# Second Hadamard stage of the down-projection weight in layer zero: rounded split on Pool and float32r matmuls in place of one fp32 matmul

A Trainium2 kernel in raw Bass, reviewed for correctness before it was run.

## The reference

~~~python
import numpy as np
import jax
import jax.numpy as jnp
def _softmax(x, axis=-1):
    return jax.nn.softmax(x, axis=axis)
def _gelu(x):
    return jax.nn.gelu(x, approximate=True)
def _silu(x):
    return jax.nn.silu(x)
def _sigmoid(x):
    return jax.nn.sigmoid(x)
def _layernorm(x, axis=-1, eps=1e-05):
    m = jnp.mean(x, axis=axis, keepdims=True)
    v = jnp.var(x, axis=axis, keepdims=True)
    return (x - m) / jnp.sqrt(v + eps)
def _scatter_add(tgt, idx, src, axis=0):
    return tgt.at[idx].add(src)
def _segment_sum(src, seg, n):
    return jax.ops.segment_sum(src, seg, n)
kernel_name = 'mk_prb_d2_jaxref_r4_535290'
def setup_inputs(seed: int=0):
    np.random.seed(seed)
    _w = jnp.asarray
    def _L0_attn_setup():
        import jax, jax.numpy as jnp
        import numpy as np
        D_MODEL = 512
        SSM_RANK = 8
        FFN_RANK = D_MODEL // 64
        EPS = 1e-05
        def _layernorm(x, gamma, beta):
            mu = jnp.mean(x, axis=-1, keepdims=True)
            var = jnp.var(x, axis=-1, keepdims=True)
            return (x - mu) * jax.lax.rsqrt(var + EPS) * gamma + beta
        def _ssm_scan(u, decay):
            a = jnp.broadcast_to(decay, u.shape)
            def combine(e1, e2):
                a1, b1 = e1
                a2, b2 = e2
                return (a1 * a2, a2 * b1 + b2)
            _, h = jax.lax.associative_scan(combine, (a, u), axis=1)
            return h
        key = jax.random.key(seed)
        ks = jax.random.split(key, 10)
        d, r, rf = (D_MODEL, SSM_RANK, FFN_RANK)
        sc = 0.01
        return {'x': jax.random.normal(ks[0], (4, 1024, d), dtype=jnp.float32), 'ln_gamma': jnp.ones((d,), jnp.float32), 'ln_beta': jnp.zeros((d,), jnp.float32), 'W_in': jax.random.normal(ks[1], (d, r), jnp.float32) * (1.0 / np.sqrt(d)), 'b_in': jnp.zeros((r,), jnp.float32), 'decay_logit': jax.random.normal(ks[2], (r,), jnp.float32), 'W_out': jax.random.normal(ks[3], (r, d), jnp.float32) * (1.0 / np.sqrt(r)), 'b_out': jnp.zeros((d,), jnp.float32), 'D_skip': jax.random.normal(ks[4], (d,), jnp.float32) * 0.1, 'W_down': jax.random.normal(ks[5], (d, rf), jnp.float32) * sc, 'b_down': jnp.zeros((rf,), jnp.float32), 'W_up': jax.random.normal(ks[6], (rf, d), jnp.float32) * sc, 'b_up': jnp.zeros((d,), jnp.float32)}
    _L0_attn_in = _L0_attn_setup()
    def _L0_ffn_setup():
        import jax, jax.numpy as jnp
        import numpy as np
        B, S, D, H = (4, 512, 512, 2048)
        def fwht(x):
            orig_shape = x.shape
            n = orig_shape[-1]
            x = x.reshape(-1, n)
            h = 1
            while h < n:
                xb = x.reshape(-1, n // (2 * h), 2, h)
                a = xb[:, :, 0, :]
                b = xb[:, :, 1, :]
                x = jnp.stack([a + b, a - b], axis=2).reshape(-1, n)
                h *= 2
            scale = jnp.asarray(1.0 / np.sqrt(n), dtype=x.dtype)
            return (x * scale).reshape(orig_shape)
        key = jax.random.key(seed)
        kx, k1, k2, k3 = jax.random.split(key, 4)
        x = jax.random.normal(kx, (B, S, D), dtype=jnp.float32)
        W1 = jax.random.normal(k1, (H, D), dtype=jnp.float32) * (1.0 / np.sqrt(D))
        W2 = jax.random.normal(k2, (D, H), dtype=jnp.float32) * (1.0 / np.sqrt(H))
        W3 = jax.random.normal(k3, (H, D), dtype=jnp.float32) * (1.0 / np.sqrt(D))
        return {'x': x, 'W1': W1, 'W2': W2, 'W3': W3}
    _L0_ffn_in = _L0_ffn_setup()
    def _L1_attn_setup():
        import jax, jax.numpy as jnp
        import numpy as np
        D_MODEL = 512
        N_HEADS = 16
        HEAD_DIM = D_MODEL // N_HEADS
        key = jax.random.key(seed)
        ks = jax.random.split(key, 5)
        b, l, d = (2, 512, D_MODEL)
        x = jax.random.normal(ks[0], (b, l, d), dtype=jnp.float32)
        s_qkv = 1.0 / np.sqrt(d)
        W_qkv = jax.random.uniform(ks[1], (3 * d, d), dtype=jnp.float32, minval=-s_qkv, maxval=s_qkv)
        b_qkv = jax.random.uniform(ks[2], (3 * d,), dtype=jnp.float32, minval=-s_qkv, maxval=s_qkv)
        W_out = jax.random.uniform(ks[3], (d, d), dtype=jnp.float32, minval=-s_qkv, maxval=s_qkv)
        b_out = jax.random.uniform(ks[4], (d,), dtype=jnp.float32, minval=-s_qkv, maxval=s_qkv)
        return {'x': x, 'W_qkv': W_qkv, 'b_qkv': b_qkv, 'W_out': W_out, 'b_out': b_out}
    _L1_attn_in = _L1_attn_setup()
    def _L1_ffn_setup():
        import jax, jax.numpy as jnp
        import numpy as np
        def _sparsify_2to4(h):
            B, S, I = h.shape
            g = h.reshape(B, S, I // 4, 4)
            a = jnp.abs(g)
            _, idx = jax.lax.top_k(a, 2)
            pos = jnp.arange(4)
            mask = (pos == idx[..., 0:1]) | (pos == idx[..., 1:2])
            return (g * mask.astype(g.dtype)).reshape(B, S, I)
        key = jax.random.key(seed)
        k1, k2, k3, k4 = jax.random.split(key, 4)
        B, S, H, I = (4, 512, 512, 2048)
        x = jax.random.normal(k1, (B, S, H), dtype=jnp.float32)
        w_gate = jax.random.normal(k2, (H, I), dtype=jnp.float32) / np.sqrt(H)
        w_up = jax.random.normal(k3, (H, I), dtype=jnp.float32) / np.sqrt(H)
        w_down = jax.random.normal(k4, (I, H), dtype=jnp.float32) / np.sqrt(I)
        return {'x': x, 'w_gate': w_gate, 'w_up': w_up, 'w_down': w_down}
    _L1_ffn_in = _L1_ffn_setup()
    _d = {'L0_attn_x': _L0_attn_in['x'], 'L0_attn_ln_gamma': _L0_attn_in['ln_gamma'], 'L0_attn_ln_beta': _L0_attn_in['ln_beta'], 'L0_attn_W_in': _L0_attn_in['W_in'], 'L0_attn_b_in': _L0_attn_in['b_in'], 'L0_attn_decay_logit': _L0_attn_in['decay_logit'], 'L0_attn_W_out': _L0_attn_in['W_out'], 'L0_attn_b_out': _L0_attn_in['b_out'], 'L0_attn_D_skip': _L0_attn_in['D_skip'], 'L0_attn_W_down': _L0_attn_in['W_down'], 'L0_attn_b_down': _L0_attn_in['b_down'], 'L0_attn_W_up': _L0_attn_in['W_up'], 'L0_attn_b_up': _L0_attn_in['b_up'], 'L0_ffn_W1': _L0_ffn_in['W1'], 'L0_ffn_W2': _L0_ffn_in['W2'], 'L0_ffn_W3': _L0_ffn_in['W3'], 'L1_attn_W_qkv': _L1_attn_in['W_qkv'], 'L1_attn_b_qkv': _L1_attn_in['b_qkv'], 'L1_attn_W_out': _L1_attn_in['W_out'], 'L1_attn_b_out': _L1_attn_in['b_out'], 'L1_ffn_w_gate': _L1_ffn_in['w_gate'], 'L1_ffn_w_up': _L1_ffn_in['w_up'], 'L1_ffn_w_down': _L1_ffn_in['w_down']}
    _x0 = _d['L0_attn_x']
    _d['L0_attn_x'] = jax.random.normal(jax.random.fold_in(jax.random.key(seed), 1), (2, 1024, 512), dtype=_x0.dtype)
    del _x0
    return _d
def reference(L0_attn_x, L0_attn_ln_gamma, L0_attn_ln_beta, L0_attn_W_in, L0_attn_b_in, L0_attn_decay_logit, L0_attn_W_out, L0_attn_b_out, L0_attn_D_skip, L0_attn_W_down, L0_attn_b_down, L0_attn_W_up, L0_attn_b_up, L0_ffn_W1, L0_ffn_W2, L0_ffn_W3, L1_attn_W_qkv, L1_attn_b_qkv, L1_attn_W_out, L1_attn_b_out, L1_ffn_w_gate, L1_ffn_w_up, L1_ffn_w_down):
    def _L0_attn_ref(x, ln_gamma, ln_beta, W_in, b_in, decay_logit, W_out, b_out, D_skip, W_down, b_down, W_up, b_up):
        import jax, jax.numpy as jnp
        import numpy as np
        D_MODEL = 512
        SSM_RANK = 8
        FFN_RANK = D_MODEL // 64
        EPS = 1e-05
        def _layernorm(x, gamma, beta):
            mu = jnp.mean(x, axis=-1, keepdims=True)
            var = jnp.var(x, axis=-1, keepdims=True)
            return (x - mu) * jax.lax.rsqrt(var + EPS) * gamma + beta
        def _ssm_scan(u, decay):
            a = jnp.broadcast_to(decay, u.shape)
            def combine(e1, e2):
                a1, b1 = e1
                a2, b2 = e2
                return (a1 * a2, a2 * b1 + b2)
            _, h = jax.lax.associative_scan(combine, (a, u), axis=1)
            return h
        xn = _layernorm(x, ln_gamma, ln_beta)
        u = jnp.einsum('bsd,dr->bsr', xn, W_in) + b_in
        decay = jax.nn.sigmoid(decay_logit)
        h = _ssm_scan(u, decay)
        x_ar = jnp.einsum('bsr,rd->bsd', h, W_out) + b_out + xn * D_skip
        x = x + x_ar
        xn2 = _layernorm(x, ln_gamma, ln_beta)
        hf = jax.nn.relu(jnp.einsum('bsd,dr->bsr', xn2, W_down) + b_down)
        x_ffn = jnp.einsum('bsr,rd->bsd', hf, W_up) + b_up
        return x + x_ffn
    def _L0_ffn_ref(x, W1, W2, W3):
        import jax, jax.numpy as jnp
        import numpy as np
        B, S, D, H = (4, 512, 512, 2048)
        def fwht(x):
            orig_shape = x.shape
            n = orig_shape[-1]
            x = x.reshape(-1, n)
            h = 1
            while h < n:
                xb = x.reshape(-1, n // (2 * h), 2, h)
                a = xb[:, :, 0, :]
                b = xb[:, :, 1, :]
                x = jnp.stack([a + b, a - b], axis=2).reshape(-1, n)
                h *= 2
            scale = jnp.asarray(1.0 / np.sqrt(n), dtype=x.dtype)
            return (x * scale).reshape(orig_shape)
        up_gate = jnp.einsum('bsd,hd->bsh', x, W1)
        up_lin = jnp.einsum('bsd,hd->bsh', x, W3)
        hidden = jax.nn.silu(up_gate) * up_lin
        hidden = fwht(hidden)
        out = jnp.einsum('bsh,dh->bsd', hidden, W2)
        return out
    def _L1_attn_ref(x, W_qkv, b_qkv, W_out, b_out):
        import jax, jax.numpy as jnp
        import numpy as np
        D_MODEL = 512
        N_HEADS = 16
        HEAD_DIM = D_MODEL // N_HEADS
        b, l, d = x.shape
        h, e = (N_HEADS, HEAD_DIM)
        qkv = x @ W_qkv.T + b_qkv
        q, k, v = jnp.split(qkv, 3, axis=-1)
        q = q.reshape(b, l, h, e)
        k = k.reshape(b, l, h, e)
        v = v.reshape(b, l, h, e)
        scale = 1.0 / jnp.sqrt(jnp.float32(e))
        scores = jnp.einsum('bqhe,bkhe->bhqk', q, k) * scale
        causal = jnp.tril(jnp.ones((l, l), dtype=bool))
        scores = jnp.where(causal[None, None], scores, -jnp.inf)
        attn = jax.nn.softmax(scores, axis=-1)
        out = jnp.einsum('bhqk,bkhe->bqhe', attn, v)
        out = out.reshape(b, l, d)
        out = out @ W_out.T + b_out
        return out
    def _L1_ffn_ref(x, w_gate, w_up, w_down):
        import jax, jax.numpy as jnp
        import numpy as np
        def _sparsify_2to4(h):
            B, S, I = h.shape
            g = h.reshape(B, S, I // 4, 4)
            a = jnp.abs(g)
            _, idx = jax.lax.top_k(a, 2)
            pos = jnp.arange(4)
            mask = (pos == idx[..., 0:1]) | (pos == idx[..., 1:2])
            return (g * mask.astype(g.dtype)).reshape(B, S, I)
        h = jax.nn.silu(jnp.einsum('bsh,hi->bsi', x, w_gate)) * jnp.einsum('bsh,hi->bsi', x, w_up)
        h_sparse = _sparsify_2to4(h)
        return jnp.einsum('bsi,ih->bsh', h_sparse, w_down)
    x = L0_attn_x
    xn = _layernorm(x, axis=-1)
    x = x + _L0_attn_ref(xn, L0_attn_ln_gamma, L0_attn_ln_beta, L0_attn_W_in, L0_attn_b_in, L0_attn_decay_logit, L0_attn_W_out, L0_attn_b_out, L0_attn_D_skip, L0_attn_W_down, L0_attn_b_down, L0_attn_W_up, L0_attn_b_up) + _L0_ffn_ref(xn, L0_ffn_W1, L0_ffn_W2, L0_ffn_W3)
    xn = _layernorm(x, axis=-1)
    x = x + _L1_attn_ref(xn, L1_attn_W_qkv, L1_attn_b_qkv, L1_attn_W_out, L1_attn_b_out) + _L1_ffn_ref(xn, L1_ffn_w_gate, L1_ffn_w_up, L1_ffn_w_down)
    return x
_drawn_inputs = setup_inputs
def setup_inputs(seed=0):
    import zlib
    import numpy as np
    out = dict(_drawn_inputs(seed))
    spreads = {'L0_attn_ln_gamma': (1.0, 0.2),
     'L0_attn_ln_beta': (0.0, 0.1),
     'L0_attn_b_in': (0.0, 0.1),
     'L0_attn_b_out': (0.0, 0.1),
     'L0_attn_b_down': (0.0, 0.8),
     'L0_attn_b_up': (0.0, 0.1)}
    factors = {'L0_attn_W_down': 8.0, 'L0_attn_W_up': 8.0, 'L1_attn_b_qkv': 8.0, 'L1_attn_b_out': 5.973}
    for name, (base, spread) in spreads.items():
        noise = np.random.default_rng([zlib.crc32(name.encode()), seed]).standard_normal(out[name].shape)
        drawn = base * np.exp(spread * noise) if base else spread * noise
        out[name] = jnp.asarray(drawn.astype(out[name].dtype))
    for name, factor in factors.items():
        out[name] = (out[name] * factor).astype(out[name].dtype)
    return out
~~~

## The kernel before

This version passed the check below.

Parts that the change does not touch are left out, as marked.

~~~python
from contextlib import ExitStack
import concourse.bass as bass
from concourse import mybir
F32 = mybir.dt.float32
F32R = mybir.dt.float32r
BF16 = mybir.dt.bfloat16
ALU = mybir.AluOpType
ACT = mybir.ActivationFunctionType
AX_X = mybir.AxisListType.X
P = 128
B, S, D = 2, 1024, 512
T = B * S
NT = T // P
KD = D // P
HID = 2048
NC = 4
NG = HID // (NC * P)
W = 512
TT = T // W
HEADS, E = 16, 32
EPS = 1e-5
def alloc(nc, ctx):
    sems = []
    def sb(name, shape, dt=F32):
        return ctx.enter_context(nc.sbuf_tensor(name, shape, dt))
    def ps(name, shape, dt=F32):
        return ctx.enter_context(nc.psum_tensor(name, shape, dt))
    def sem(name):
        sems.append(nc.alloc_semaphore(name))
        return sems[-1]
    ctx.callback(lambda: sems and nc.clear_and_free_semaphores(sems))
    return sb, ps, sem
def phase(nc, program, *args):
    program(nc, *args)
    nc.all_engine_barrier()
class Tally:
    def __init__(self, sem):
        self.sem, self.n = sem, 0
    def up(self):
        self.n += 1
        return self.sem
def layer_zero(nc, t, ident, x_hi, x_lo, spare, half_turned, parked):
    R = 8
    NCH = HID // P
    UNITS = TT * NG
    J = W // P
    RING = 3
    FLAT = KD * P
    QUARTERS = 4
    Q = NT // QUARTERS
    SL = 4
    SR = NCH // SL
    FIRST = 4
    ROOT = float(1.0 / HID ** 0.5)
    with ExitStack() as ctx:
        sb, ps, named = alloc(nc, ctx)
        def sem(name):
            return named("z_" + name)
        res = sb("res0", [P, NT, D])
        gu_hi = sb("gu_hi", [P, NC, 2, KD, P], F32R)
        gu_lo = sb("gu_lo", [P, NC, 2, KD, P], F32R)
        raw = sb("raw", [P, RING, FLAT])
        n1_at = [0, nc.sbuf_base + 4 * NC * W, 0, 0]
        h_hi = sb("h_hi", [P, 2, NC, W], F32R)
        at = nc.sbuf_base
        n1_at[0] = at + 4 * NC * W
        sb("hid_slab", [P, 2 * NC * W])
        hid = nc.alloc_sbuf_tensor_at("hid", [P, 2, NC, W], F32, offset=at)
        h_lo = nc.alloc_sbuf_tensor_at("h_lo", [P, 2, NC, W], F32R, offset=at)
        n1_at[2] = nc.sbuf_base
        d_hi = sb("d_hi", [P, NC, D], F32R)
        n1_at[3] = nc.sbuf_base
        d_lo = sb("d_lo", [P, NC, D], F32R)
        n1 = [nc.alloc_sbuf_tensor_at(f"n1_{q}", [P, Q, D], F32, offset=n1_at[q]) for q in range(QUARTERS)]
        late = nc.sbuf_base
        sb("late_slab", [P, 2 * SR * D])
        homes = spare + [late, late + 4 * SR * D]
        rot = [nc.alloc_sbuf_tensor_at(f"rot{i}", [P, SR, D], F32, offset=homes[i]) for i in range(SL)]
        skip = nc.alloc_sbuf_tensor_at("skip", [P, D], F32, offset=late)
        wide = nc.alloc_sbuf_tensor_at("wide", [P, D], F32R, offset=late + 4 * D)
        up_w = nc.alloc_sbuf_tensor_at("up_w", [P, D], F32R, offset=late + 8 * D)
        low = nc.alloc_sbuf_tensor_at("low", [3 * R, W], F32, offset=late + 12 * D)
        stack = nc.alloc_sbuf_tensor_at("state_stack", [P, W], F32R, offset=late + 16 * D)
        tok = nc.alloc_sbuf_tensor_at("tok", [P, 2, D], F32, offset=late + 20 * D)
        mix = nc.alloc_sbuf_tensor_at("mix", [P, D], F32, offset=late + 28 * D)
        turn_w = sb("turn_w", [P, 2, P])
        stats = sb("stats", [P, NT, 6])
        mv = sb("mv", [P, NT, 2])
        var, sd, inv, t1 = (sb(n, [P, NT]) for n in ("z_var", "z_sd", "z_inv", "z_t1"))
        inv2, neg3 = (sb(n, [P, NT]) for n in ("inv2", "neg3"))
        inv1, neg1 = (sb(n, [P, NT]) for n in ("inv1", "neg1"))
        col = sb("col", [P, KD * (4 + 3 * R)])
        gamma, beta, dskip, b_out = (col[:, KD * i:KD * i + KD] for i in range(4))
        w_in, w_down, w_out_t = (col[:, KD * (4 + R * i):KD * (4 + R * i + R)].rearrange("p (k r) -> p k r", k=KD)
                                 for i in range(3))
        fold = sb("fold", [P, KD, 3 * R])
        shift_w = sb("shift_w", [P, KD, 2 * R])
        wide_t = sb("wide_t", [P, KD, R + 2])
        fold_r = sb("fold_r", [P, KD, 2, 3 * R], F32R)
        ones = sb("ones", [P, P])
        sums = sb("sums", [P, 4 * R])
        both = sb("both", [P, 2 * R])
        logit = sb("logit", [R, 1])
        decay = sb("decay", [R, 1])
        carry = sb("carry", [R, 1])
        low_p = sb("low_p", [P, NT, 3 * R])
        u_tok = sb("u_tok", [P, NT, R + 1])
        rest = sb("rest", [P, NT, R])
        tmp = sb("tmp", [P, NT, R])
        q_tok = sb("q_tok", [P, Q, R])
        hf = sb("hf", [P, Q, R + 1])
        q_w = sb("q_w", [P, R], F32R)
        p_gate = ps("p_gate", [P, 2, W])
        p_up = ps("p_up", [P, 2, W])
        p_out = ps("p_out", [P, 2, W])
        p_side = ps("p_side", [P, 2, W])
        eye_in, turn_in, const_in, rows_in = sem("eye_in"), sem("turn_in"), sem("const_in"), sem("rows_in")
        x_in = [sem(f"x_in{q}") for q in range(QUARTERS)]
        raw_in = [sem(f"raw_in{i}") for i in range(RING)]
        slice_in = [sem(f"slice_in{s}") for s in range(SL)]
        half_out = [sem(f"half_out{s}") for s in range(SL)]
        tok_in = [sem(f"tok_in{i}") for i in range(2)]
        res_out = [sem(f"res_out{q}") for q in range(QUARTERS)]
        var_done, sd_done, mean_neg, n1_done = sem("var_done"), sem("sd_done"), sem("mean_neg"), sem("n1_done")
        turned, x_round, x_split = sem("turned"), sem("x_round"), sem("x_split")
        pool_step, raw_split = sem("pool_step"), sem("raw_split")
        rot_done, rot_copied, tok_normed = sem("rot_done"), sem("rot_copied"), sem("tok_normed")
        d_turned, d_round, d_split = sem("d_turned"), sem("d_round"), sem("d_split")
        gate_done, up_done, silu_done, hid_done = sem("gate_done"), sem("up_done"), sem("silu_done"), sem("hid_done")
        hi_done, lo_done, out_done, added = sem("hi_done"), sem("lo_done"), sem("out_done"), sem("added")
        fold_done, low_done, low_copied = sem("fold_done"), sem("low_done"), sem("low_copied")
        low_turned, low_kept = sem("low_turned"), sem("low_kept")
        setup_done, sums_copied, wide_round, wide_split = (sem("setup_done"), sem("sums_copied"), sem("wide_round"),
                                                           sem("wide_split"))
        rows_done, up_round, up_split, decayed = sem("rows_done"), sem("up_round"), sem("up_split"), sem("decayed")
        u_ready, u_turned, u_copied, scanned = sem("u_ready"), sem("u_turned"), sem("u_copied"), sem("scanned")
        s_round, s_split, q_done, q_copied = sem("s_round"), sem("s_split"), sem("q_done"), sem("q_copied")
        wide_done, x2_done, tok_free = sem("wide_done"), sem("x2_done"), sem("tok_free")
        hf_done, hf_turned, hf_round, hf_split = sem("hf_done"), sem("hf_turned"), sem("hf_round"), sem("hf_split")
        widened, up_added = sem("widened"), sem("up_added")
        scale2, mean3 = sem("scale2"), sem("mean3")
        chain = sem("dve_chain")
        block = ctx.enter_context(nc.Block())
        def gu_item(g, c, j):
            return 12 * g + 2 * c + j
        def d_item(g, c):
            return 12 * g + 8 + c
        def landed(engine, k):
            engine.wait_ge(raw_in[k % RING], 16 * (k // RING + 1))
        def halves_before(u, c, j):
            n = 2 * c + j + 1
            return [divmod(n, 2)] if u == 0 and 2 <= n < 2 * SL else []
        def downs_before(u, c, j):
            return [(u // TT, c - 1 + j)] if u % TT == 1 and c in (1, 3) else []
        @block.sync
        def _(sp):
            xt = t["x"].rearrange("(n p) d -> p n d", p=P)
            w2c = t["w2t"].rearrange("(p c) d -> p c d", p=P)
            halves = half_turned.rearrange("c p d -> p c d")
            chunks = half_turned.rearrange("c (b a) d -> (c b) a d", a=NCH)
            rows = parked.rearrange("(n p) d -> p n d", p=P)
            def load_raw(k):
                if k >= RING:
# ... lines 164 to 166 left out
                    else:
                        sp.wait_ge(d_turned, NC * g + i - 8 + 1)
                g, i = divmod(k, 12)
                src = t["wgu0"][g, i // 2][:, i % 2].rearrange("p k m -> p (k m)") if i < 8 else chunks[:, NC * g + i - 8]
                sp.dma_start(raw[:, k % RING], src).then_inc(raw_in[k % RING], 16)
            def load_x(q):
                for h in range(2):
# ... lines 174 to 189 left out
            load_x(0)
            sp.dma_start(turn_w[:], t["turns"]).then_inc(turn_in, 16)
            load_slice(0)
            sp.dma_start(ident[:], t["eye"]).then_inc(eye_in, 16)
# ... lines 194 to 222 left out
            sp.wait_ge(up_split, 1)
            load_tok(0)
            load_tok(1)
            for k in range(12 + RING, 23):
                load_raw(k)
            for i in range(2, 4):
                load_tok(i)
            for k in range(23, 27):
                load_raw(k)
            for i in range(4, 10):
                load_tok(i)
            for k in range(27, 35):
                load_raw(k)
            for i in range(10, 12):
                load_tok(i)
            for k in range(35, 39):
                load_raw(k)
            for i in range(12, 16):
                load_tok(i)
            for k in range(39, 48):
                load_raw(k)
            for q in range(QUARTERS):
                store_res(q)
            for q in range(QUARTERS):
                sp.wait_ge(res_out[q], 32)
        @block.gpsimd
        def _(pool):
            step = Tally(pool_step)
            def split(k, hi, lo):
                landed(pool, k)
                pool.tensor_scalar(hi, raw[:, k % RING], 1.0, 0.0, ALU.mult, ALU.add).then_inc(step.up(), 1)
                pool.wait_ge(step.sem, step.n)
                pool.tensor_tensor(lo, raw[:, k % RING], hi.bitcast(F32), ALU.subtract).then_inc(raw_split, 1)
            def split_gu(g):
                for c in range(NC):
                    if g:
                        pool.wait_ge(up_done, NC * (TT * g - 1) + c + 1)
                    for j in range(2):
                        split(gu_item(g, c, j), gu_hi[:, c, j].rearrange("p k m -> p (k m)"),
                              gu_lo[:, c, j].rearrange("p k m -> p (k m)"))
            pool.memset(ones[:], 1.0).then_inc(step.up(), 1)
            pool.memset(u_tok[:], 1.0).then_inc(step.up(), 1)
            pool.memset(hf[:], 1.0).then_inc(step.up(), 1)
            split_gu(0)
            pool.wait_ge(const_in, 48)
            def by_col(v):
                return v.unsqueeze(2).to_broadcast([P, KD, R])
            pool.tensor_tensor(fold[:, :, 0:R], w_in, by_col(gamma), ALU.mult).then_inc(step.up(), 1)
            pool.tensor_tensor(fold[:, :, R:2 * R], w_down, by_col(gamma), ALU.mult).then_inc(step.up(), 1)
            pool.tensor_tensor(shift_w[:, :, 0:R], w_in, by_col(beta), ALU.mult).then_inc(step.up(), 1)
            pool.tensor_tensor(shift_w[:, :, R:2 * R], w_down, by_col(beta), ALU.mult).then_inc(step.up(), 1)
            pool.tensor_tensor(wide_t[:, :, R + 1], gamma, dskip, ALU.mult).then_inc(step.up(), 1)
            pool.tensor_tensor(wide_t[:, :, R], beta, dskip, ALU.mult).then_inc(step.up(), 1)
            pool.tensor_copy(wide_t[:, :, 0:R], w_out_t).then_inc(step.up(), 1)
            pool.wait_ge(step.sem, step.n)
            pool.tensor_tensor(wide_t[:, :, R], wide_t[:, :, R], b_out, ALU.add).then_inc(step.up(), 1)
            pool.tensor_tensor(fold[:, :, 2 * R:], fold[:, :, R:2 * R], by_col(wide_t[:, :, R + 1]),
                               ALU.mult).then_inc(step.up(), 1)
            pool.wait_ge(step.sem, step.n)
            pool.tensor_scalar(fold_r[:, :, 0], fold[:], 1.0, 0.0, ALU.mult, ALU.add).then_inc(step.up(), 1)
            pool.wait_ge(step.sem, step.n)
            pool.tensor_tensor(fold_r[:, :, 1], fold[:], fold_r[:, :, 0].bitcast(F32), ALU.subtract).then_inc(fold_done, 1)
            pool.wait_ge(half_out[2], 16)
            pool.wait_ge(half_out[3], 16)
            pool.memset(wide[:].bitcast(F32), 0.0).then_inc(rows_done, 1)
            pool.memset(up_w[:].bitcast(F32), 0.0).then_inc(rows_done, 1)
            pool.memset(stack[:].bitcast(F32), 0.0).then_inc(rows_done, 1)
            pool.memset(q_w[:].bitcast(F32), 0.0).then_inc(rows_done, 1)
            for g in range(1, NG):
                split_gu(g)
        @block.tensor
        def _(pe):
            def turn(q, k, bank):
                if k == 0:
                    pe.wait_ge(n1_done, Q * q + Q)
                for j in range(J):
                    mm = pe.transpose(bank[:, j * P:(j + 1) * P], n1[q][:, j, k * P:(k + 1) * P], ident[:, :])
                mm.then_inc(turned, 1)
            def turn_side(q, k):
                n = KD * (q - 1) + k
                if n >= 2:
                    pe.wait_ge(x_split, n + 3)
                turn(q, k, p_side[:, k % 2])
            def rotate(s, h):
                if h == 0:
                    pe.wait_ge(slice_in[s], 16)
                for i in range(2):
                    n = SR * s + 2 * h + i
                    if n >= 2:
                        pe.wait_ge(rot_copied, n - 1)
                    pe.matmul(p_out[:, i], turn_w[:, 0], rot[s][:, 2 * h + i], start=True, stop=True).then_inc(rot_done, 1)
            def turn_down(g, c):
                k = d_item(g, c)
                landed(pe, k)
                if c >= 2:
                    pe.wait_ge(d_split, NC * g + c - 1)
                elif g:
                    pe.wait_ge(added, J * (TT * g - 1) + c + 3)
                else:
                    pe.wait_ge(rot_copied, NCH)
                pe.matmul(p_out[:, c % 2], turn_w[:, 1], raw[:, k % RING], start=True, stop=True).then_inc(d_turned, 1)
            def low_rank(q):
                if q == 0:
                    pe.wait_ge(fold_done, 1)
                    pe.wait_ge(x_split, KD * QUARTERS)
                else:
                    pe.wait_ge(low_copied, q)
                o = p_side[0:3 * R, 0]
                for k in range(KD):
                    pe.matmul(o, fold_r[:, k, 0], x_hi[:, q, k], start=(k == 0), stop=False)
                    pe.matmul(o, fold_r[:, k, 0], x_lo[:, q, k], start=False, stop=False)
                    mm = pe.matmul(o, fold_r[:, k, 1], x_hi[:, q, k], start=False, stop=(k == KD - 1))
                mm.then_inc(low_done, 1)
            def turn_low(q):
                pe.wait_ge(low_copied, q + 1)
                if q:
                    pe.wait_ge(low_kept, q)
                for j in range(J):
                    mm = pe.transpose(p_side[:, 1, 3 * R * j:3 * R * (j + 1)], low[0:3 * R, j * P:(j + 1) * P],
                                      ident[0:3 * R, 0:3 * R])
                mm.then_inc(low_turned, 1)
            def set_up():
                pe.wait_ge(low_copied, QUARTERS)
                for k in range(KD):
                    pe.matmul(p_side[:, 0, 0:2 * R], ones[:, :], fold[:, k, 0:2 * R], start=(k == 0), stop=(k == KD - 1))
                for k in range(KD):
                    pe.matmul(p_side[:, 0, 2 * R:4 * R], ones[:, :], shift_w[:, k], start=(k == 0), stop=(k == KD - 1))
                for k in range(KD):
                    mm = pe.matmul(p_side[0:R + 1, 0, 64:64 + R], wide_t[:, k, 0:R + 1], fold[:, k, R:2 * R],
                                   start=(k == 0), stop=(k == KD - 1))
                mm.then_inc(setup_done, 1)
            def turn_wide():
                pe.wait_ge(low_kept, QUARTERS)
                for k in range(KD):
# ... lines 357 to 373 left out
            def output(u, j):
# ... lines 375 to 380 left out
                for c in range(NC):
                    pe.matmul(p_out[:, j % 2], h_hi[:, u % 2, c, rows], d_hi[:, c], start=(c == 0), stop=False)
                    pe.matmul(p_out[:, j % 2], h_hi[:, u % 2, c, rows], d_lo[:, c], start=False, stop=False)
                    mm = pe.matmul(p_out[:, j % 2], h_lo[:, u % 2, c, rows], d_hi[:, c], start=False, stop=(c == NC - 1))
                mm.then_inc(out_done, 1)
            def turn_u(q):
                if q == 0:
# ... lines 388 to 395 left out
            def widen(q, j):
# ... lines 397 to 410 left out
                pe.matmul(p_side[:, (j + 1) % 2], stack[0:64 + R + 1, j * P:(j + 1) * P], wide[0:64 + R + 1, :],
                          start=True, stop=True).then_inc(wide_done, 1)
            def turn_hf(q):
                pe.wait_ge(hf_done, q + 1)
# ... lines 415 to 418 left out
            def widen_up(q, j):
# ... lines 420 to 425 left out
                pe.matmul(p_side[:, j % 2], stack[0:64 + R + 1, j * P:(j + 1) * P], up_w[0:64 + R + 1, :],
                          start=True, stop=True).then_inc(widened, 1)
            def before_half(u, c, j):
                q, odd = divmod(u - FIRST, 2)
# ... lines 430 to 486 left out
            def turn_last(q, k, bank):
# ... lines 488 to 497 left out
                for j in range(J):
                    mm = pe.transpose(bank[:, j * P:(j + 1) * P], res[:, Q * q + j, k * P:(k + 1) * P], ident[:, :])
                mm.then_inc(turned, 1)
            tail = (p_gate[:, 0], p_gate[:, 1], p_up[:, 0], p_up[:, 1])
            pe.wait_ge(turn_in, 16)
# ... lines 503 to 530 left out
        def _(act):
# ... lines 532 to 550 left out
            def x_round_quarter(q, last):
                if q == 3 and not last:
                    act.wait_ge(half_out[0], 16)
                for k in range(KD):
                    act.wait_ge(turned, KD * (QUARTERS * last + q) + k + 1)
                    act.activation(x_hi[:, q, k], bank_of(q, k, last), ACT.Copy).then_inc(x_round, 1)
            def rot_copy(s, h):
                for i in range(2):
                    m = 2 * h + i
                    act.wait_ge(rot_done, SR * s + m + 1)
                    act.activation(rot[s][:, m], p_out[:, i], ACT.Copy).then_inc(rot_copied, 1)
            def down_round(g, c):
                act.wait_ge(d_turned, NC * g + c + 1)
                if g == 0:
                    act.wait_ge(turned, 3 * KD)
                act.activation(d_hi[:, c], p_out[:, c % 2], ACT.Copy, scale=ROOT).then_inc(d_round, 1)
            def low_copy(q):
                act.wait_ge(low_done, q + 1)
# ... lines 569 to 606 left out
            def silu(u, c):
                act.wait_ge(gate_done, NC * u + c + 1)
                if u == 1:
                    act.wait_ge(turned, KD)
                if u >= 2:
                    act.wait_ge(out_done, J * (u - 1))
                act.activation(hid[:, u % 2, c], p_gate[:, c % 2], ACT.Silu).then_inc(silu_done, 1)
            def hi(u, c):
                act.wait_ge(hid_done, NC * u + c + 1)
                if u == 1:
                    act.wait_ge(turned, 2 * KD)
                act.activation(h_hi[:, u % 2, c], hid[:, u % 2, c], ACT.Copy).then_inc(hi_done, 1)
            def quarter(q):
# ... lines 620 to 695 left out
        def _(dve):
# ... lines 697 to 738 left out
            def x_rest(q, last):
                if q == 3 and not last:
                    dve.wait_ge(half_out[1], 16)
                for k in range(KD):
                    dve.wait_ge(x_round, KD * (QUARTERS * last + q) + k + 1)
                    dve.tensor_tensor(x_lo[:, q, k], bank_of(q, k, last), x_hi[:, q, k].bitcast(F32),
                                      ALU.subtract).then_inc(x_split, 1)
            def down_rest(g, c):
                dve.wait_ge(d_round, NC * g + c + 1)
                if g == 0:
                    dve.wait_ge(turned, 4 * KD)
                dve.scalar_tensor_tensor(d_lo[:, c], p_out[:, c % 2], ROOT, d_hi[:, c].bitcast(F32), ALU.mult,
                                         ALU.subtract).then_inc(d_split, 1)
            def low_keep(q):
                dve.wait_ge(low_turned, q + 1)
# ... lines 754 to 759 left out
            def set_up():
# ... lines 761 to 770 left out
                dve.tensor_tensor(q_w[32:32 + R + 1], p_side[0:R + 1, 0, 64:64 + R], q_w[0:R + 1].bitcast(F32),
                                  ALU.subtract).then_inc(wide_split, 1)
            def set_up_wide():
                dve.wait_ge(wide_round, 2)
                dve.tensor_tensor(wide[32:32 + R + 1], p_side[0:R + 1, 1], wide[0:R + 1].bitcast(F32),
                                  ALU.subtract).then_inc(wide_split, 1)
                dve.wait_ge(rows_in, 48)
                dve.tensor_tensor(skip[:], skip[:], mix[:], ALU.mult).then_inc(step.up(), 1)
                dve.wait_ge(up_round, 2)
                dve.tensor_tensor(up_w[32:32 + R + 1], tok[0:R + 1, 0], up_w[0:R + 1].bitcast(F32),
                                  ALU.subtract).then_inc(up_split, 1)
                dve.wait_ge(step.sem, step.n)
            def scan(q):
# ... lines 784 to 791 left out
            def stack_rest(q):
                dve.wait_ge(s_round, 2 * q + 2)
                dve.tensor_tensor(stack[64:64 + R + 1], low[0:R + 1], stack[0:R + 1].bitcast(F32),
                                  ALU.subtract).then_inc(s_split, 1)
            def weigh_tok(i):
                dve.wait_ge(tok_normed, i + 1)
# ... lines 798 to 800 left out
            def add_states(i):
# ... lines 802 to 807 left out
                q, j = divmod(i, Q)
                dve.wait_ge(added, J * (5 if q == 1 and j >= 2 else (0, 1, 6, 7)[q]) + j + 1)
                dve.tensor_tensor(res[:, i], res[:, i], tok[:, i % 2], ALU.add).then_inc(tok_free, 1)
            def feed(q):
# ... lines 812 to 822 left out
            def stack_hf_rest(q):
                dve.wait_ge(hf_round, 2 * q + 2)
                dve.tensor_tensor(stack[64:64 + R + 1], p_side[0:R + 1, 1], stack[0:R + 1].bitcast(F32),
                                  ALU.subtract).then_inc(hf_split, 1)
            def add_up(i):
                dve.wait_ge(widened, i + 1)
# ... lines 829 to 836 left out
            def lo(u, c):
                dve.wait_ge(hi_done, NC * u + c + 1)
                dve.tensor_tensor(h_lo[:, u % 2, c], hid[:, u % 2, c], h_hi[:, u % 2, c].bitcast(F32),
                                  ALU.subtract).then_inc(lo_done, 1)
            def add(u, j):
                if u < TT and j == 0:
                    dve.wait_ge(n1_done, Q * u + Q)
                dve.wait_ge(out_done, J * u + j + 1)
                if u == 4 or u == 5 and j < 2:
                    dve.wait_ge(tok_free, Q * (u % TT) + j + 1)
                if 8 <= u < 12:
                    dve.wait_ge(up_added, Q * (u % TT) + j + 1)
                r = res[:, Q * (u % TT) + j]
                dve.tensor_tensor(r, r, p_out[:, j % 2], ALU.add).then_inc(added, 1)
            def last_moments(q):
                dve.wait_ge(added, J * (TT * (NG - 1) + q + 1))
# ... lines 853 to 944 left out
STACKS = 16 * 16
# ... lines 946 to 956 left out
def project_qkv(nc, wqk, wv, qk_bias, qk_scale, masks, x_hi, x_lo, qk_dram, v_dram, stack, v_first, mask):
    QUADS = HEADS // 4
    QK = 2 * B * 2
    BANKS = 4
    with ExitStack() as ctx:
# ... lines 962 to 991 left out
        def _(sp):
            def load_w(quad, i, first=False):
                if not first:
                    sp.wait_ge(w_split[i], quad)
# ... lines 996 to 1034 left out
        def _(pool):
            def split_w(quad, i, first=False):
                pool.wait_ge(w_loaded[i], 16 * (quad + 1))
                if not first:
# ... lines 1039 to 1041 left out
                pool.wait_ge(w_rounded[i], quad + 1)
                pool.tensor_tensor(w_lo[:, i], raw_w[:, i], w_hi[:, i].bitcast(F32), ALU.subtract).then_inc(w_split[i], 1)
            pool.memset(one[:], 1.0).then_inc(one_set, 1)
            pool.wait_ge(one_set, 1)
            for i in range(2):
                split_w(0, i, True)
            for k in range(KD):
                pool.wait_ge(wv_loaded, 16 * KD)
                pool.tensor_scalar(v_hi[:, k], raw_v[:, k], 1.0, 0.0, ALU.mult, ALU.add).then_inc(wv_rounded, 1)
                pool.wait_ge(wv_rounded, k + 1)
                pool.tensor_tensor(v_lo[:, k], raw_v[:, k], v_hi[:, k].bitcast(F32), ALU.subtract).then_inc(wv_split, 1)
            with pool.Fori(1, QUADS) as quad:
                for i in range(2):
# ... lines 1055 to 1105 left out
        def _(dve):
            def body(it, first):
                for m in range(QK):
# ... lines 1109 to 1117 left out
                    hi, lo = (qk[:, m // 2 % 2, half, part * W:(part + 1) * W] for half in range(2))
                    dve.tensor_copy(hi, val[:, m % 2]).then_inc(qk_rounded, 1)
                    dve.wait_ge(qk_rounded, QK * it + m + 1)
                    dve.tensor_tensor(lo, val[:, m % 2], hi.bitcast(F32), ALU.subtract).then_inc(qk_split, 1)
            dve.wait_ge(consts, 32)
            dve.tensor_scalar(bias[:], bias[:], scale[:, 0:1], None, ALU.mult).then_inc(scale_done, 1)
            dve.wait_ge(scale_done, 1)
            body(0, True)
            for m in range(NT):
                dve.wait_ge(v_rounded, m + 1)
                dve.tensor_tensor(v[:, m % BANKS, :, :, 1, :], p_v[:, m % BANKS].rearrange("p (q h e) -> p q h e", q=QUADS, h=4),
                                  v[:, m % BANKS, :, :, 0, :].bitcast(F32), ALU.subtract).then_inc(v_split, 1)
            dve.wait_ge(mask_loaded, 16)
            dve.tensor_copy(mask[:], mask_f[:])
            with dve.Fori(1, QUADS) as it:
                body(it, False)
def attention(nc, mask, stack, v, ident, qk_dram, v_dram, o_dram, total, o_both, o_stored, load_next):
    G = 2
    QB = 4
    QUADS = HEADS // 4
    HB = B * 4
    ROWS = QB * G
    BL = 12
    TB = 3
    PT = 6
    OS = len(o_stored)
    AHEAD, BEHIND = 2, 1
    ORDER = {
# ... lines 1146 to 1162 left out
    with ExitStack() as ctx:
# ... lines 1164 to 1230 left out
        def _(pe):
            def score(it, h, r):
# ... lines 1233 to 1241 left out
                pe.matmul(p_score[:, r % 2, r * P:(r + 1) * P], mask[:, 1], mask[:, 0], start=False,
                          stop=True).then_inc(scored, 1)
            def turn(it, h, j):
                g, kb, c0 = block_of(j)
# ... lines 1246 to 1248 left out
                for i in range(c0 // P, QB):
                    mm = pe.transpose(p_turn[:, (BL * h + j) % TB, i * P:(i + 1) * P],
                                      prob[g][:, h % 2, i, kb * P:(kb + 1) * P], ident[:, :])
                mm.then_inc(turned, 1)
            def weigh(it, h, j):
                b, pr, a = place_of(h)
# ... lines 1255 to 1267 left out
        def _(act):
            def exp(it, h, r):
                b, pr, a = place_of(h)
                act.wait_ge(topped, ROWS * (HB * it + h) + r + 1)
                wait(act, turned, BL * (HB * it + h - 2) + (r + 1 if r < QB else QB + r + 1))
                sums = total[:, bass.ds(QB * G * 4 * (B * it + b) + 4 * r + 2 * pr + a, 1)]
                act.activation(prob[r // QB][:, h % 2, r % QB, 0:width_of(r)], p_score[:, r % 2, 0:width_of(r)], ACT.Exp,
                               bias=top[:, r:r + 1], accum_out=sums).then_inc(exped, 1)
            def round_block(it, h, j):
                g, kb, c0 = block_of(j)
                act.wait_ge(turned, BL * (HB * it + h) + j + 1)
                wait(act, weighted, BL * (HB * it + h) + j - PT + 1)
                act.activation(pt_hi[:, (BL * h + j) % PT, c0:W], p_turn[:, (BL * h + j) % TB, c0:W],
                               ACT.Copy).then_inc(rounded, 1)
            def read_o(it, h, g):
                a = h % 2
                act.wait_ge(weighted, BL * (HB * it + h) + (BL if g else QB))
                wait(act, o_stored[(G * h + g) % OS], 16 * (G * HB // OS * it + (G * h + g) // OS))
                act.activation(o_both[:, (G * h + g) % OS], p_o[64 * a:64 * a + 64, :], ACT.Copy).then_inc(o_read, 1)
            run({"engine": act, "exp": exp, "round": round_block, "read_o": read_o}, ORDER["scalar"])
        @block.vector
        def _(dve):
            def top_row(it, h, r):
                dve.wait_ge(scored, ROWS * (HB * it + h) + r + 1)
                wait(dve, exped, ROWS * (HB * it + h - 1) + r + 1)
                dve.tensor_reduce(top[:, r:r + 1], p_score[:, r % 2, 0:width_of(r)], AX_X, ALU.max,
                                  negate=True).then_inc(topped, 1)
            def rest(it, h, j):
                g, kb, c0 = block_of(j)
                slot = (BL * h + j) % PT
                dve.wait_ge(rounded, BL * (HB * it + h) + j + 1)
                dve.tensor_tensor(pt_lo[:, slot, c0:W], p_turn[:, (BL * h + j) % TB, c0:W], pt_hi[:, slot, c0:W].bitcast(F32),
                                  ALU.subtract).then_inc(split, 1)
            run({"engine": dve, "top": top_row, "rest": rest}, ORDER["vector"])
RING = 4
def gate_up_block(t, k):
    return t["wgu1"][k // 8, k % 8 // 2][:, k % 2].rearrange("p k m -> p (k m)")
def layer_end(nc, t, x_at, total, ident, x_hi, x_lo, raw, raw_in, o_stored, o_dram, inv_dram, parked, out):
    UNITS = TT * NG
    J = W // P
    QUADS = HEADS // 4
    FLAT = KD * P
    with ExitStack() as ctx:
# ... lines 1311 to 1357 left out
        def gu_item(g, c, j):
            return 12 * g + 2 * c + j
        def d_item(g, c):
            return 12 * g + 8 + c
        def wo_item(q):
            return 12 * NG + q
        LAST = [("unit", u) for u in range(UNITS - 1)] + [("rows", 0), ("unit", UNITS - 1)] + [("rows", q) for q in range(1, TT)]
# ... lines 1365 to 1372 left out
        def _(sp):
# ... lines 1374 to 1376 left out
            def load_raw(k):
# ... lines 1378 to 1384 left out
                else:
                    src = t["wd1"][g, i - 8]
                sp.dma_start(raw[:, k % RING], src).then_inc(raw_in[k % RING], 16)
            def load_res(q):
                a = slice(J * q, J * q + J)
# ... lines 1390 to 1438 left out
        def _(pool):
            step = Tally(pool_step)
            def split(k, hi, lo):
                pool.wait_ge(raw_in[k % RING], 16 * (k // RING + 1))
                pool.tensor_scalar(hi, raw[:, k % RING], 1.0, 0.0, ALU.mult, ALU.add).then_inc(step.up(), 1)
                pool.wait_ge(step.sem, step.n)
                pool.tensor_tensor(lo, raw[:, k % RING], hi.bitcast(F32), ALU.subtract).then_inc(raw_split, 1)
            def add_bias(q):
                if q == 0:
# ... lines 1448 to 1452 left out
            for g in range(NG):
# ... lines 1454 to 1459 left out
                if g:
                    pool.wait_ge(out_done, J * TT * g)
                for c in range(NC):
                    split(d_item(g, c), d_hi[:, c], d_lo[:, c])
# ... lines 1464 to 1477 left out
        def _(pe):
# ... lines 1479 to 1490 left out
            def output(n, j):
                what, u = LAST[n]
                if what == "unit":
                    s = u % 2
                    hi, lo, w_hi, w_lo = h_hi[:, s], h_lo[:, s], d_hi, d_lo
                    if j == 0:
                        pe.wait_ge(raw_split, d_item(u // TT, NC - 1) + 1)
                        pe.wait_ge(lo_done, NC * u + NC)
                else:
# ... lines 1500 to 1505 left out
                elif n:
                    pe.wait_ge(added, J * (n - (1 if n < UNITS - 1 else 2)) + j + 1)
                rows = slice(j * P, (j + 1) * P)
                for c in range(NC):
                    pe.matmul(bank(n, j), hi[:, c, rows], w_hi[:, c], start=(c == 0), stop=False)
                    pe.matmul(bank(n, j), hi[:, c, rows], w_lo[:, c], start=False, stop=False)
                    mm = pe.matmul(bank(n, j), lo[:, c, rows], w_hi[:, c], start=False, stop=(c == NC - 1))
                mm.then_inc(out_done, 1)
            for u in range(UNITS):
                for c in range(NC):
# ... lines 1516 to 1530 left out
        def _(act):
            def silu(u, c):
                n = NC * u + c
                act.wait_ge(gate_done, n + 1)
                if u >= 2:
                    act.wait_ge(out_done, J * (u - 1))
                act.activation(hid[:, u % 2, c], p_gate[:, c % 2], ACT.Silu).then_inc(silu_done, 1)
                act.wait_ge(hid_done, n + 1)
# ... lines 1539 to 1545 left out
            for u in range(UNITS):
# ... lines 1547 to 1552 left out
                if u == 0:
                    silu(1, 0)
                    act.wait_ge(inv_turned, 1)
                    act.activation(inv_t[:].rearrange("p k n -> p (k n)"), p_out[:, 0, 0:2 * P], ACT.Copy).then_inc(inv_copied, 1)
                for c in range(NC):
                    act.wait_ge(kept, NC * u + c + 1)
# ... lines 1559 to 1563 left out
        def _(dve):
# ... lines 1565 to 1571 left out
            def choose(u):
# ... lines 1573 to 1577 left out
                lead = both[:, 0]
                dve.tensor_tensor(lead, both[:, 0], both[:, 1], ALU.subtract).then_inc(step.up(), 1)
                dve.wait_ge(step.sem, step.n)
                dve.tensor_tensor(vote[:, 0], first[:, 0], lead, ALU.add).then_inc(step.up(), 1)
# ... lines 1582 to 1651 left out
def two_layers(nc, t, out):
    half_turned = nc.dram_tensor("w2_half_turned", [HID // P, P, D], F32, kind="Internal").ap()
    parked = nc.dram_tensor("res_parked", [T, D], F32, kind="Internal").ap()
    qk_dram = nc.dram_tensor("qk_parked", [HEADS // 2 * B, 2, P, S], F32, kind="Internal").ap()
    v_dram = nc.dram_tensor("v_parked", [HEADS // 4 * B, P, 8 * S // P * E], F32, kind="Internal").ap()
    o_dram = nc.dram_tensor("o_parked", [HEADS // 4, 2, P, T], F32, kind="Internal").ap()
    inv_dram = nc.dram_tensor("inv_parked", [HEADS * NT, P], F32, kind="Internal").ap()
# ... lines 1659 to 1733 left out
def kernel(**inputs):
# ... lines 1735 to 1738 left out
    aps = {n[3:]: nc.dram_tensor(n, v.shape, mybir.dt.from_np(v.dtype), kind="ExternalInput").ap() for n, v in arrays.items()}
    out = nc.dram_tensor("out_0", (T, D), F32, kind="ExternalOutput").ap()
# ... lines 1741 to 1744 left out
~~~

## The change

The second rotation of W2 multiplies each half-turned chunk by a fixed matrix, so far as one fp32 matmul straight from the load ring. The new code has Pool split each chunk into a float32r high part, held for the moment in `d_hi[:, c]`, and a float32r rest written over the raw slot through the alias `half_lo`. TensorE then accumulates two float32r matmuls with `turn_r`, an alias of `turn_w[:, 1]`, to avoid the slower fp32 path. Scaling by ROOT and the final hi/lo split on ScalarE and VectorE stay as they were, and no SBUF is added.

~~~diff
--- before.py
+++ after.py
@@ -58,9 +58,11 @@
             return named("z_" + name)
         res = sb("res0", [P, NT, D])
         gu_hi = sb("gu_hi", [P, NC, 2, KD, P], F32R)
         gu_lo = sb("gu_lo", [P, NC, 2, KD, P], F32R)
+        raw_at = nc.sbuf_base
         raw = sb("raw", [P, RING, FLAT])
+        half_lo = nc.alloc_sbuf_tensor_at("half_lo", [P, RING, FLAT], F32R, offset=raw_at)
         n1_at = [0, nc.sbuf_base + 4 * NC * W, 0, 0]
         h_hi = sb("h_hi", [P, 2, NC, W], F32R)
         at = nc.sbuf_base
         n1_at[0] = at + 4 * NC * W
@@ -82,9 +84,11 @@
         low = nc.alloc_sbuf_tensor_at("low", [3 * R, W], F32, offset=late + 12 * D)
         stack = nc.alloc_sbuf_tensor_at("state_stack", [P, W], F32R, offset=late + 16 * D)
         tok = nc.alloc_sbuf_tensor_at("tok", [P, 2, D], F32, offset=late + 20 * D)
         mix = nc.alloc_sbuf_tensor_at("mix", [P, D], F32, offset=late + 28 * D)
+        turn_at = nc.sbuf_base
         turn_w = sb("turn_w", [P, 2, P])
+        turn_r = nc.alloc_sbuf_tensor_at("turn_r", [P, P], F32R, offset=turn_at + 4 * P)
         stats = sb("stats", [P, NT, 6])
         mv = sb("mv", [P, NT, 2])
         var, sd, inv, t1 = (sb(n, [P, NT]) for n in ("z_var", "z_sd", "z_inv", "z_t1"))
         inv2, neg3 = (sb(n, [P, NT]) for n in ("inv2", "neg3"))
@@ -124,8 +128,9 @@
         var_done, sd_done, mean_neg, n1_done = sem("var_done"), sem("sd_done"), sem("mean_neg"), sem("n1_done")
         turned, x_round, x_split = sem("turned"), sem("x_round"), sem("x_split")
         pool_step, raw_split = sem("pool_step"), sem("raw_split")
         rot_done, rot_copied, tok_normed = sem("rot_done"), sem("rot_copied"), sem("tok_normed")
+        half_split = sem("half_split")
         d_turned, d_round, d_split = sem("d_turned"), sem("d_round"), sem("d_split")
         gate_done, up_done, silu_done, hid_done = sem("gate_done"), sem("up_done"), sem("silu_done"), sem("hid_done")
         hi_done, lo_done, out_done, added = sem("hi_done"), sem("lo_done"), sem("out_done"), sem("added")
         fold_done, low_done, low_copied = sem("fold_done"), sem("low_done"), sem("low_copied")
@@ -252,8 +257,21 @@
                 landed(pool, k)
                 pool.tensor_scalar(hi, raw[:, k % RING], 1.0, 0.0, ALU.mult, ALU.add).then_inc(step.up(), 1)
                 pool.wait_ge(step.sem, step.n)
                 pool.tensor_tensor(lo, raw[:, k % RING], hi.bitcast(F32), ALU.subtract).then_inc(raw_split, 1)
+            def split_half(g, c):
+                k = d_item(g, c)
+                landed(pool, k)
+                if c == 0:
+                    if g:
+                        pool.wait_ge(out_done, J * TT * g)
+                    else:
+                        pool.wait_ge(turned, 3 * KD)
+                hi = d_hi[:, c]
+                pool.tensor_scalar(hi, raw[:, k % RING], 1.0, 0.0, ALU.mult, ALU.add).then_inc(step.up(), 1)
+                pool.wait_ge(step.sem, step.n)
+                pool.tensor_tensor(half_lo[:, k % RING], raw[:, k % RING], hi.bitcast(F32),
+                                   ALU.subtract).then_inc(half_split, 1)
             def split_gu(g):
                 for c in range(NC):
                     if g:
                         pool.wait_ge(up_done, NC * (TT * g - 1) + c + 1)
@@ -287,10 +305,14 @@
             pool.memset(wide[:].bitcast(F32), 0.0).then_inc(rows_done, 1)
             pool.memset(up_w[:].bitcast(F32), 0.0).then_inc(rows_done, 1)
             pool.memset(stack[:].bitcast(F32), 0.0).then_inc(rows_done, 1)
             pool.memset(q_w[:].bitcast(F32), 0.0).then_inc(rows_done, 1)
+            for c in range(NC):
+                split_half(0, c)
             for g in range(1, NG):
                 split_gu(g)
+                for c in range(NC):
+                    split_half(g, c)
         @block.tensor
         def _(pe):
             def turn(q, k, bank):
                 if k == 0:
@@ -312,16 +334,17 @@
                         pe.wait_ge(rot_copied, n - 1)
                     pe.matmul(p_out[:, i], turn_w[:, 0], rot[s][:, 2 * h + i], start=True, stop=True).then_inc(rot_done, 1)
             def turn_down(g, c):
                 k = d_item(g, c)
-                landed(pe, k)
+                pe.wait_ge(half_split, NC * g + c + 1)
                 if c >= 2:
                     pe.wait_ge(d_split, NC * g + c - 1)
                 elif g:
                     pe.wait_ge(added, J * (TT * g - 1) + c + 3)
                 else:
                     pe.wait_ge(rot_copied, NCH)
-                pe.matmul(p_out[:, c % 2], turn_w[:, 1], raw[:, k % RING], start=True, stop=True).then_inc(d_turned, 1)
+                pe.matmul(p_out[:, c % 2], turn_r[:], d_hi[:, c], start=True, stop=False)
+                pe.matmul(p_out[:, c % 2], turn_r[:], half_lo[:, k % RING], start=False, stop=True).then_inc(d_turned, 1)
             def low_rank(q):
                 if q == 0:
                     pe.wait_ge(fold_done, 1)
                     pe.wait_ge(x_split, KD * QUARTERS)
~~~

## The check

The check is the build for the chip, then a run in the instruction-level simulator with its race detector on. The run must end, and the outputs must be finite and agree with the reference within bounds. The ways it can end:

A. it passes
B. a data race: two accesses to the same memory (SBUF, PSUM or DRAM) that nothing orders, a PSUM bank conflict among them
C. a semaphore race: a wait that different increments can meet, or an increment or clear that is not ordered with a wait and can change what the wait sees
D. deadlock or hang: instructions wait on each other for ever, whether the build finds the cycle, the simulator stops, or the run times out
E. NaN or inf turns up in an output or on the way
F. wrong values: finite, but they differ from the reference by more than the check allows
G. a read of memory that was never written or still holds another tile's data, or an access out of bounds
H. the build refuses the kernel: no space, an operand or instruction that the hardware rules do not allow, or a check of the builder such as low-precision accumulation
I. the chip stops the program with an error

## The review, before the run

**Aliases.** `turn_w` is [P, 2, P] fp32, so `turn_at + 4 * P` is the first byte of `turn_w[:, 1]`. `half_lo` has the shape and start of `raw`. Both bases are read just before the `sb` call, as `at` is for `hid` and `h_lo`. FLAT = 512 = D, so `half_lo[:, k % RING]` and `d_hi[:, c]` are both [128, 512].

**`d_hi[:, c]` as scratch, g = 0.** Its bytes are all of `n1[2]` (8192 bytes each). Pool waits `turned >= 3 * KD`, which is the last transpose of quarter 2. TensorE waits `n1_done` before those transposes, so the writers of `n1[2]` are ordered too.

**`d_hi[:, c]`, g > 0.** Pool waits `out_done >= J * TT * g`, so every output of group g-1 is finished. VectorE's read in `down_rest` is covered if `output` waits for the weight split; that line is hidden, but the old version needed it too. Afterwards the chain is Pool, `half_split`, TensorE, `d_turned`, then ScalarE's final write.

**Raw ring.** `split_half` does not increment `raw_split`, so the reload counts for gate/up items keep their meaning. Reload of a down slot still waits `d_turned`, now carried by the second matmul. Pool's reads and its in-place write come before `half_split`, hence before that. Item 11 reuses item 8's slot only after `d_turned >= 1`.

**Pool against Pool.** The subtract waits on `step.sem` after the rounding write and the raw read. The in-place subtract covers identical elements, as `h_lo` over `hid` does.

**Counts.** `half_split` reaches NC*g + c + 1 in the order TensorE waits for it. Only Pool increments it.

**PSUM.** `p_out[:, c % 2]` is one bank. The first matmul has `start=True`, the second continues the group, and the waits on `added`, `d_split` and `rot_copied` are unchanged.

**Deadlock, g > 0.** `split_half(g, 0)` needs output(4g-1, 3), so TensorE must issue that before `turn_down(g, 0)`. The old version needed the same order: otherwise ScalarE's write of `d_hi[:, 0]` would have raced with that output. `split_gu(g)` runs first and depends only on unit 4g-1. Holding `split_gu(g+1)` behind the halves costs nothing, since it waits for unit 4g+3 while the halves are used in unit 4g+1.

**Deadlock, g = 0.** This deserves the least trust, because the schedule is in omitted lines. Two edges are new.
- Quarter 2 must be turned before `turn_down(0, 0)` in unit 1, c = 1. The old code already needed 4 * KD turns before `turn_down(0, 2)` in c = 3, through `d_split` and `down_rest`. ScalarE takes a quarter's four turns as one block, so a quarter straddling the downs is unlikely.
- `split_half` sits behind `const_in`, the fold and `half_out[2]`/`[3]`. The half stores were already needed to load items 8 to 11. The constants must be issued before SP blocks in `load_raw(11)`, which is likely since they depend on nothing.

**Float32r rules.** `d_hi` and `half_lo` are written as float32r by Pool. `turn_r` is never written as float32r: its bytes come by DMA through the fp32 view. "DMA: Bandwidth & Descriptors" in the Trainium skill says a float32r destination counts as a cast, which only the Pool queue may do; the fp32 view avoids that. The attention phase appears to load its split q/k from fp32 DRAM for matmuls too, so DMA-fed operands seem accepted. A producer check remains a small risk.

**Numerics.** The matrix should hold only 0 and ±1, because ROOT is applied later, so float32r represents it exactly. High part plus rounded rest keeps nearly fp32 accuracy, in line with the splits elsewhere. No unwritten bytes are read: `turn_in` is awaited at the start of the TensorE program.

Chances: A 74%, B 4%, C 1%, D 10%, E 1%, F 3%, G 1%, H 5%, I 1%.

Forecast: A

## The result

The version read memory that it had not written, or went out of bounds.

~~~text
RuntimeError: Attempt to read data for sbuf tensor turn_r_67 (id: 37) accessed memory that's potentially conflicting with
  - turn_w (line 25, 
~~~

## The repair

A later version passed the same check. Against the failing version:

~~~diff
--- before.py
+++ after.py
@@ -79,21 +79,20 @@
         homes = spare + [late, late + 4 * SR * D]
         rot = [nc.alloc_sbuf_tensor_at(f"rot{i}", [P, SR, D], F32, offset=homes[i]) for i in range(SL)]
         skip = nc.alloc_sbuf_tensor_at("skip", [P, D], F32, offset=late)
         wide = nc.alloc_sbuf_tensor_at("wide", [P, D], F32R, offset=late + 4 * D)
         up_w = nc.alloc_sbuf_tensor_at("up_w", [P, D], F32R, offset=late + 8 * D)
         low = nc.alloc_sbuf_tensor_at("low", [3 * R, W], F32, offset=late + 12 * D)
         stack = nc.alloc_sbuf_tensor_at("state_stack", [P, W], F32R, offset=late + 16 * D)
         tok = nc.alloc_sbuf_tensor_at("tok", [P, 2, D], F32, offset=late + 20 * D)
         mix = nc.alloc_sbuf_tensor_at("mix", [P, D], F32, offset=late + 28 * D)
-        turn_at = nc.sbuf_base
         turn_w = sb("turn_w", [P, 2, P])
-        turn_r = nc.alloc_sbuf_tensor_at("turn_r", [P, P], F32R, offset=turn_at + 4 * P)
+        turn_r = sb("turn_r", [P, P], F32R)
         stats = sb("stats", [P, NT, 6])
         mv = sb("mv", [P, NT, 2])
         var, sd, inv, t1 = (sb(n, [P, NT]) for n in ("z_var", "z_sd", "z_inv", "z_t1"))
         inv2, neg3 = (sb(n, [P, NT]) for n in ("inv2", "neg3"))
         inv1, neg1 = (sb(n, [P, NT]) for n in ("inv1", "neg1"))
         col = sb("col", [P, KD * (4 + 3 * R)])
         gamma, beta, dskip, b_out = (col[:, KD * i:KD * i + KD] for i in range(4))
         w_in, w_down, w_out_t = (col[:, KD * (4 + R * i):KD * (4 + R * i + R)].rearrange("p (k r) -> p k r", k=KD)
                                  for i in range(3))
@@ -300,18 +299,20 @@
             pool.tensor_scalar(fold_r[:, :, 0], fold[:], 1.0, 0.0, ALU.mult, ALU.add).then_inc(step.up(), 1)
             pool.wait_ge(step.sem, step.n)
             pool.tensor_tensor(fold_r[:, :, 1], fold[:], fold_r[:, :, 0].bitcast(F32), ALU.subtract).then_inc(fold_done, 1)
             pool.wait_ge(half_out[2], 16)
             pool.wait_ge(half_out[3], 16)
             pool.memset(wide[:].bitcast(F32), 0.0).then_inc(rows_done, 1)
             pool.memset(up_w[:].bitcast(F32), 0.0).then_inc(rows_done, 1)
             pool.memset(stack[:].bitcast(F32), 0.0).then_inc(rows_done, 1)
             pool.memset(q_w[:].bitcast(F32), 0.0).then_inc(rows_done, 1)
+            pool.wait_ge(turn_in, 16)
+            pool.tensor_scalar(turn_r[:], turn_w[:, 1], 1.0, 0.0, ALU.mult, ALU.add).then_inc(half_split, 1)
             for c in range(NC):
                 split_half(0, c)
             for g in range(1, NG):
                 split_gu(g)
                 for c in range(NC):
                     split_half(g, c)
         @block.tensor
         def _(pe):
             def turn(q, k, bank):
@@ -329,19 +330,19 @@
                 if h == 0:
                     pe.wait_ge(slice_in[s], 16)
                 for i in range(2):
                     n = SR * s + 2 * h + i
                     if n >= 2:
                         pe.wait_ge(rot_copied, n - 1)
                     pe.matmul(p_out[:, i], turn_w[:, 0], rot[s][:, 2 * h + i], start=True, stop=True).then_inc(rot_done, 1)
             def turn_down(g, c):
                 k = d_item(g, c)
-                pe.wait_ge(half_split, NC * g + c + 1)
+                pe.wait_ge(half_split, NC * g + c + 2)
                 if c >= 2:
                     pe.wait_ge(d_split, NC * g + c - 1)
                 elif g:
                     pe.wait_ge(added, J * (TT * g - 1) + c + 3)
                 else:
                     pe.wait_ge(rot_copied, NCH)
                 pe.matmul(p_out[:, c % 2], turn_r[:], d_hi[:, c], start=True, stop=False)
                 pe.matmul(p_out[:, c % 2], turn_r[:], half_lo[:, k % RING], start=False, stop=True).then_inc(d_turned, 1)
             def low_rank(q):
~~~

## Which parts matter

Each of these was run through the same check:

- only the part of the repair at lines 88 to 90 (from `turn_at = nc.sbuf_base`) of the failing version: read memory that it had not written, or went out of bounds ("RuntimeError: Attempt to read data for sbuf tensor turn_r (id: 37) accessed memory that's uninitialized")
- only the part of the repair at lines 309 to 309 (from `for c in range(NC):`) of the failing version: read memory that it had not written, or went out of bounds ("RuntimeError: Attempt to read data for sbuf tensor d_hi (id: 18) accessed memory that's potentially conflicting with /   - n1_2_54 (line 76, ")
- only the part of the repair at lines 338 to 338 (from `pe.wait_ge(half_split, NC * g + c + 1)`) of the failing version: read memory that it had not written, or went out of bounds, as before
- the repair without its part at lines 88 to 90 (from `turn_at = nc.sbuf_base`) of the failing version: read memory that it had not written, or went out of bounds ("RuntimeError: Attempt to read data for sbuf tensor turn_w (id: 36) accessed memory that's potentially conflicting with /   - turn_r_67 (line 90, ")
- the repair without its part at lines 309 to 309 (from `for c in range(NC):`) of the failing version: read memory that it had not written, or went out of bounds ("RuntimeError: Attempt to read data for sbuf tensor turn_r (id: 37) accessed memory that's uninitialized")
- the repair without its part at lines 338 to 338 (from `pe.wait_ge(half_split, NC * g + c + 1)`) of the failing version: read memory that it had not written, or went out of bounds ("RuntimeError: Attempt to read data for sbuf tensor d_hi (id: 18) accessed memory that's potentially conflicting with /   - n1_2_54 (line 76, ")

## Why

**The fault.** The bytes read as `turn_r` are never written through `turn_r`. The failing version places it over the second half of `turn_w` with `turn_r = nc.alloc_sbuf_tensor_at("turn_r", [P, P], F32R, offset=turn_at + 4 * P)`. The only write of those bytes in the printed code is `sp.dma_start(turn_w[:], t["turns"]).then_inc(turn_in, 16)`, which goes through the other name.

The simulator attributes written bytes to the tensor that wrote them, so after this load they belong to `turn_w`. The printed code first reads `turn_r` in `turn_down`, in `pe.matmul(p_out[:, c % 2], turn_r[:], d_hi[:, c], start=True, stop=False)`. That read is refused with "Attempt to read data for sbuf tensor turn_r_67 (id: 37) accessed memory that's potentially conflicting with", naming `turn_w`. Waiting on `turn_in` does not help, because the load's timing is not the objection.

The change's other two reused areas do not have this gap. Pool writes `d_hi[:, c]` and `half_lo[:, k % RING]` through those names before `half_split` lets TensorE read them.

**What the repair does.** Three parts work together.

- `turn_r = sb("turn_r", [P, P], F32R)` gives the operand its own bytes.
- `pool.tensor_scalar(turn_r[:], turn_w[:, 1], 1.0, 0.0, ALU.mult, ALU.add).then_inc(half_split, 1)`, placed after `pool.wait_ge(turn_in, 16)`, fills them through `turn_r`. The output is F32R, in the same form as the other rounding writes.
- `pe.wait_ge(half_split, NC * g + c + 2)` accounts for the extra increment. `half_split` is now 1 after this fill and 2 after the first `split_half`.

**What the runs decide.**

- Own storage alone: `turn_r` is "uninitialized". The repair without the Pool part gives the same message. So separate storage without a write is not enough.
- The Pool part alone: the refused tensor becomes `d_hi`, in conflict with `n1_2_54`. The old wait for 1 at g = 0, c = 0 is met by the fill of `turn_r`, so TensorE reads `d_hi[:, 0]` before Pool has written it. The repair without the `+ 2` gives the same message. The third part is therefore bookkeeping for the new increment and has no bearing on the original fault.
- The `+ 2` alone fails in the same class. Its message is not printed.
- The repair without separate storage: a read of `turn_w` conflicts with `turn_r_67`. Writing through the alias moves the claim on the bytes, and some later read through `turn_w` is refused.

All three parts are needed as written. They cure the missing write, since the bytes read as `turn_r` are now written through `turn_r`.

**Not settled.**

- The `turn_w` read refused in the run without separate storage is not identified. `rotate` reads `turn_w[:, 0]`, which is other bytes, and `pe.wait_ge(rot_copied, NCH)` puts every rotation before the first `turn_down`. The Pool fill's own read appears to have passed in the run of that part alone, since `half_split` had to rise before `d_hi` was read. The reader may be in omitted lines.
- No run isolates `pool.wait_ge(turn_in, 16)`.
- Reading `turn_w[:, 1]` through a bitcast, with no second tensor, was not run.

## On a chip

Probably only the checker objects: by the code, `turn_r` names the bytes that the DMA loaded into `turn_w[:, 1]`, and TensorE waits `turn_in` before it starts. Nothing shown says how a chip treats a float32r operand whose bits were never rounded to that type, nor what values the matrix holds. That it would be harmless is therefore an inference from the code.

## The review in hindsight

The review found the decisive fact and then let it go. It wrote "`turn_r` is never written as float32r: its bytes come by DMA through the fp32 view", but treated this only as a question of float32r rules, with a producer check as "a small risk". It closed G with "No unwritten bytes are read: `turn_in` is awaited at the start of the TensorE program". That shows the load has landed. It does not show that the tensor being read is the one that wrote the bytes.

The comparison with the attention phase did not test the point either. Loading from fp32 DRAM does not mean that the operand is read through a different tensor from the one the load wrote.

One question put to each new `alloc_sbuf_tensor_at` would have shown it: which instruction has this name as its output? For `half_lo` it is Pool's subtract. For `d_hi`, an older name whose use as scratch is new, it is Pool's rounding write. For `turn_r` there is none in the diff. Several existing aliases in the printed code follow the same habit: `h_lo` is written by `lo`, and `wide`, `up_w` and `stack` by memsets.

The chances, G 1% against D 10%, put the doubt in the omitted schedule rather than in this printed line. The work on `d_hi` over `n1[2]` and on the ring agrees with the repaired version, which kept those lines and passed. The count of `half_split` was right for the failing version; the repair shifts its wait by one because of the new increment.

## What to carry to other kernels

When a change lays a second tensor over existing SBUF bytes, find the instruction that writes through the new name before the first read through it. A semaphore on the write made through the old name does not satisfy the simulator's check. A write through the alias moves the claim on the bytes, so any later read through the old name must be found as well. If the repair adds an increment to a counted semaphore, recheck every wait on it and shift those that count increments made after the new one: here the unshifted wait let TensorE read `d_hi` before Pool had written it.
